# Two routed expert feed-forward layers around a selective state-space layer

A Trainium2 kernel in raw Bass, and a series of changes to it. Each change is traced through the code, then its result is given.

The kernel runs in two blocks, each with one program per engine and a barrier of all engines between the two, and it orders the programs with hand-placed semaphores. In the first block the vector engine computes the normalisation statistics of the 2048 tokens and routes them. GpSimd then gathers their rows in 23 tiles of 128, the tensor engine applies the chosen expert's weights, and GpSimd scatters the results into `x_rows`. The second block reloads `x_rows` into `x_tok`, runs convolution, projections and a state recurrence over `B_diag` and `c_rows`, and then repeats the expert layer into `out`. Ring buffers such as `xs_sb` (10 slots) and `ys_sb` (4 slots) have a semaphore per slot, and `pool_chain` and `chain` make an engine wait for its own last instruction.

## The inputs

The reference program's inputs, by name, type and shape:

~~~text
L0_attn_x: float32 [2, 1024, 128]
L0_attn_W_in: float32 [128, 512]
L0_attn_conv_w: float32 [256, 4]
L0_attn_conv_b: float32 [256]
L0_attn_W_x: float32 [256, 96]
L0_attn_W_dt: float32 [64, 256]
L0_attn_b_dt: float32 [256]
L0_attn_A_log: float32 [256, 16]
L0_attn_D_skip: float32 [256]
L0_attn_W_out: float32 [256, 128]
L0_attn_ln_g: float32 [128]
L0_attn_ln_b: float32 [128]
L0_ffn_router_w: float32 [128, 8]
L0_ffn_router_b: float32 [8]
L0_ffn_w1: float32 [8, 128, 1024]
L0_ffn_w2: float32 [8, 512, 128]
~~~

## The kernel

This version passes the check below. Parts that the changes do not touch are left out, as marked.

~~~python
from contextlib import ExitStack
import concourse.bass as bass
from concourse import mybir
ALU = mybir.AluOpType
ACT = mybir.ActivationFunctionType
AX = mybir.AxisListType
F32 = mybir.dt.float32
BF16 = mybir.dt.bfloat16
I32 = mybir.dt.int32
U32 = mybir.dt.uint32
P = 128
EPS = 1e-5
GROUP = 4
def macaron_kernel(nc, x_in, W_in, conv_w, conv_b, W_x, W_dt, b_dt, A_log, D_skip, W_out, ln_g, ln_b,
                   router_w, router_b, w1, w2, out):
    B, L, D = x_in.shape
    N = B * L
    NT = N // P
    NG = NT // GROUP
    E = router_w.shape[1]
    F = w2.shape[1]
    FC = F // P
    DI = W_out.shape[0]
    NH = DI // P
    S = A_log.shape[1]
    TAPS = conv_w.shape[1]
    R = W_dt.shape[0]
    BC = R + 2 * S
    CH = 512
    NC = N // CH
    CPB = L // CH
    SLOT_TILES = (N + E * (P - 1)) // P
    PAD = TAPS - 1
    LOG_P = P.bit_length() - 1
    M_LOADS = 9 + 2 * NH
    RW = D + 4
    PROB, RSTD, SHIFT = D, D + 1, D + 2
    XS_RING, AHEAD, YS_RING = 10, 8, 4
    W1_RING, NORM_RING, TURN_RING, U_RING = 3, 4, 3, 3
    LAG = 2
    EARLY_EXPERTS = 5
    FULL = N // P
    BIG = float(1 << 30)
    ds = bass.ds
    assert D == P and NH == 2 and E == 8 and 2 * S == 32 and SLOT_TILES % 2 == 1
    with ExitStack() as ctx:
        def sb(name, shape, dt=F32):
            return ctx.enter_context(nc.sbuf_tensor(name, shape, dt))
        def sem(name):
            return ctx.enter_context(nc.semaphore(name))
        token_rows = nc.dram_tensor("token_rows", (N, RW), F32).ap()
        c_rows = nc.dram_tensor("c_rows", (S, N), F32).ap()
        x_rows = nc.dram_tensor("x_rows", (N, D), F32).ap()
        B_diag = nc.dram_tensor("B_diag", (B, S, 2, P * P), F32).ap()
# ... lines 55 to 80 left out
        conv_w_sb = sb("conv_w_sb", [P, NH, TAPS])
        conv_b_sb = sb("conv_b_sb", [P, NH])
        D_skip_sb = sb("D_skip_sb", [P, NH])
        D_diag = sb("D_diag", [P, NH, P])
        A_sb = sb("A_sb", [P, NH, S])
        neg_A = sb("neg_A", [P, NH * S])
        ln_g_sb = sb("ln_g_sb", [P, D])
        ln_b_sb = sb("ln_b_sb", [P, D])
        x_tok = sb("x_tok", [P, NT, RW])
        xn_tok = sb("xn_tok", [P, NT * D])
        xnT = sb("xnT", [P, N])
        stats = sb("stats", [P, NT, 6])
        mean_sum = sb("mean_sum", [P, NT])
        mean_diff = sb("mean_diff", [P, NT])
        spread = sb("spread", [P, NT])
        std = sb("std", [P, NT])
        var_sb = sb("var_sb", [P, NT])
        eps_sb = sb("eps_sb", [P, 1])
        rstd_try = sb("rstd_try", [P, NT])
        rstd_fix = sb("rstd_fix", [P, NT])
        o_sum = sb("o_sum", [P, NT])
        o_rstd = sb("o_rstd", [P, NT])
        W_mean = sb("W_mean", [P, NH])
        rstd, shift = x_tok[:, :, RSTD], x_tok[:, :, SHIFT]
        logits = sb("logits", [P, NT, E])
        top_logit = sb("top_logit", [P, NT])
# ... lines 107 to 130 left out
        H_RING, DECAY_RING, SCALED_RING = 4, 4, 2
        C_RING, HC_RING = 3, 3
        TB = L // P
        ACT_TILES, DIAG_TILES, DIAG_RING = TB - 2, 2, 4
        assert (C_RING + HC_RING + CPB) * L == E * 2 * F and CPB == B == NH == 2
        phase = sb("phase", [P, NH * B * (PAD + L) + 16 * CH])
        def carve(*shapes):
            views, at = [], 0
# ... lines 139 to 150 left out
        xs_sb, xsn_sb, xsT_sb, w1_tile, gate_sb, u_sb, ys_sb, lanes, tiles1, tiles2 = carve(
            (P, XS_RING, RW), (P, NORM_RING, D), (P, TURN_RING, P), (P, W1_RING, 2 * F), (P, 2, F), (P, U_RING, F),
            (P, YS_RING, D),
            (P, NT * P // 2), (P, NT * SLOT_TILES // 2), (P, NT * 2 * SLOT_TILES // 2))
        at_lane = lanes.bitcast(BF16).rearrange("p (i m k) -> p i m k", m=P, k=2)
# ... lines 156 to 174 left out
        psum = ctx.enter_context(nc.psum_tensor("psum", [P, 8, 512], F32))
# ... lines 176 to 186 left out
        def norm_sems(tag):
            return {n: sem(f"{tag}_{n}") for n in (
                "var_ready", "std_ready", "shift_ready", "xn_even", "xn_odd")}
# ... lines 190 to 204 left out
        FF = [ffn_sems("ffn0", 0), ffn_sems("ffn1", 1)]
        FF[0].update({n: sem(f"ffn0_{n}") for n in ("router_psum", "router_ready")})
        M = {n: sem(f"m_{n}") for n in (
# ... lines 208 to 219 left out
        def x_row(j):
            return x_tok[:, j, 0:D]
        def norm_variance(dve, s, src, arrives, tiles):
            for j in range(tiles.start, tiles.stop):
                if arrives and j % GROUP == 0:
                    signal, count = arrives[j // GROUP]
                    dve.wait_ge(signal, count)
                last = nc.vector.bn_stats(stats[:, j, :], src(j))
            norm_spread(dve, s, last, tiles)
# ... lines 229 to 237 left out
        def norm_shift(s, tiles):
            nc.vector.scalar_tensor_tensor(out=shift[:, tiles], in0=mean_sum[:, tiles], scalar=-0.5,
                                           in1=rstd[:, tiles], op0=ALU.mult, op1=ALU.mult
                                           ).then_inc(s["shift_ready"], 1)
        def norm_rstd(dve, s, tiles, turn):
            fix, guess, variance = rstd_fix[:, tiles], rstd_try[:, tiles], var_sb[:, tiles]
            dve.wait_ge(s["var_ready"], turn)
            nc.vector.tensor_scalar(variance, spread[:, tiles], 1.0 / D, EPS, ALU.mult, ALU.add)
            dve.wait_ge(s["std_ready"], turn)
            chain(dve, nc.vector.reciprocal(guess, std[:, tiles]))
            chain(dve, nc.vector.scalar_tensor_tensor(out=fix, in0=guess, scalar=-0.5, in1=guess, op0=ALU.mult,
                                                      op1=ALU.mult))
# ... lines 250 to 252 left out
        ALL = slice(0, NT)
        def norm_statistics(dve, s, src, arrives):
            norm_variance(dve, s, src, arrives, ALL)
            norm_rstd(dve, s, ALL, 1)
        def normalise_vector(s, src, j):
            nc.vector.tensor_scalar(xn_tok[:, j * D:(j + 1) * D], src(j), x_tok[:, j, RSTD:RSTD + 1],
                                    x_tok[:, j, SHIFT:SHIFT + 1], ALU.mult, ALU.add).then_inc(s["xn_even"], 1)
        def normalise_scalar(s, src, j):
            nc.scalar.activation(xn_tok[:, j * D:(j + 1) * D], src(j), ACT.Identity, bias=x_tok[:, j, SHIFT:SHIFT + 1],
                                 scale=x_tok[:, j, RSTD:RSTD + 1]).then_inc(s["xn_odd"], 1)
        def deviation(act, s, tiles=ALL, turn=1):
            act.wait_ge(s["var_ready"], turn)
            nc.scalar.activation(std[:, tiles], spread[:, tiles], ACT.Sqrt, bias=eps_sb[:, 0:1], scale=1.0 / D
                                 ).then_inc(s["std_ready"], 1)
        def chain(dve, instruction):
            dve_count[0] += 1
            instruction.then_inc(dve_step, 1)
            dve.wait_ge(dve_step, dve_count[0])
        def keep_warm(count, bank):
            for _ in range(count):
                nc.tensor.matmul(psum[:, bank, 0:P], ident[:], ident[:], start=True, stop=True)
        def pool_chain(pool, instruction):
            pool_count[0] += 1
            instruction.then_inc(pool_step, 1)
            pool.wait_ge(pool_step, pool_count[0])
        by_token = "(j p) d -> p j d"
        def wait_scattered(sp, f):
            for k in range(YS_RING):
                sp.wait_ge(f["ys_stored"][k], f["ys_before"][k] + 16 * ((SLOT_TILES - 1 - k) // YS_RING + 1))
        def store_rows(sp, f):
            sp.wait_ge(f["row_ready"], 1)
            for g in range(0, NG, 2):
                store_group(nc.sync, f, g)
        def store_group(engine, f, g):
            engine.dma_start(token_rows[g * CH:(g + 1) * CH, :].rearrange(by_token, p=P),
                             x_tok[:, g * GROUP:(g + 1) * GROUP, :]).then_inc(f["row_stored"], 16)
        def ys_bank(t):
            return psum[:, 6 - t % 2, 0:D]
        def xsT_bank(t):
            return psum[:, 7 - 3 * (t % 2), 0:P]
        def ffn_gpsimd(pool, f, into):
            def gather(t):
                if t == FULL:
                    pool.wait_ge(f["token_row_ready"], 2)
                if t >= XS_RING:
                    pool.wait_ge(f["ys_ready"], t - XS_RING + 1)
                nc.gpsimd.indirect_dma_start(xs_sb[:, t % XS_RING, :], None, token_rows,
                                             bass.IndirectOffsetOnAxis(ap=token_row[:, t:t + 1], axis=0)
                                             ).then_inc(f["xs_loaded"][t % XS_RING], 16)
            def scatter(t):
                pool.wait_ge(f["ys_ready"], t + 1)
                nc.gpsimd.indirect_dma_start(into, bass.IndirectOffsetOnAxis(ap=token_row[:, t:t + 1], axis=0),
                                             ys_sb[:, t % YS_RING, :], None).then_inc(f["ys_stored"][t % YS_RING], 16)
            pool.wait_ge(f["row_stored"], 16 * NG)
            pool.wait_ge(f["token_row_ready"], 1)
            for t in range(AHEAD):
                gather(t)
            for t in range(SLOT_TILES):
                if t + AHEAD < SLOT_TILES:
                    gather(t + AHEAD)
                scatter(t)
        def ffn_vector(dve, f, arrives):
            dve.wait_ge(loaded_small, 32)
            dve.wait_ge(consts_ready, 1)
            dve.wait_ge(f["logits_psum"], NT)
            per_token = [P, NT, E]
            top = top_logit[:].unsqueeze(2).broadcast_to(per_token)
            chain(dve, nc.vector.tensor_tensor(logits[:], psum[:, 4, 0:NT * E].rearrange("p (j e) -> p j e", e=E),
                                               rstd.unsqueeze(2).broadcast_to(per_token), ALU.mult))
            norm_shift(f, ALL)
            chain(dve, nc.vector.tensor_tensor(logits[:], logits[:],
                                               router_b_sb[:].unsqueeze(1).broadcast_to(per_token), ALU.add))
            chain(dve, nc.vector.tensor_reduce(top_logit[:], logits[:], AX.X, ALU.max))
            sub = nc.vector.tensor_tensor(logits[:], logits[:], top, ALU.subtract)
# ... lines 327 to 337 left out
            dve.wait_ge(f["shift_ready"], 1)
            nc.vector.tensor_scalar(x_tok[:, :, PROB], expo_sum[:], 0.5, None, ALU.mult).then_inc(f["row_ready"], 1)
            dve.wait_ge(f["prefix_psum"], 2)
            before_less_tile, of_tile = psum[:, 5, 0:E * NT], psum[:, 6, 0:E * NT]
# ... lines 342 to 351 left out
            chain(dve, nc.vector.tensor_tensor(slot_of[:], slot_of[:], chosen[:], ALU.mult))
            with nc.allow_low_precision(reason="a slot is a whole number below 4096"):
                chain(dve, nc.vector.tensor_reduce(slot[:], slot_of[:].rearrange("p e j -> p j e"), AX.X, ALU.add))
            nc.vector.tensor_scalar(slot_parts_i[:, 0, :], slot[:], LOG_P, None, ALU.arith_shift_right)
            chain(dve, nc.vector.tensor_scalar(slot_parts_i[:, 1, :], slot[:], P - 1, None, ALU.bitwise_and))
            chain(dve, nc.vector.tensor_copy(slot_parts[:], slot_parts_i[:]))
            def by_pairs(row, n):
                return row.rearrange("p (i k) -> p i k", k=2).unsqueeze(2).broadcast_to([P, row.shape[1] // 2, n, 2])
# ... lines 360 to 363 left out
            nc.vector.tensor_tensor(at_tile[:, 1], at_one[:], by_pairs(token_tile[:], SLOT_TILES),
                                    ALU.mult).then_inc(f["at_tile_ready"], 1)
            for g in range(NG):
                pairs = slice(g * GROUP // 2, (g + 1) * GROUP // 2)
                nc.vector.tensor_tensor(at_lane[:, pairs], by_pairs(slot_parts[:, 1, g * GROUP:(g + 1) * GROUP], P),
                                        lane_number[:].unsqueeze(1).broadcast_to([P, GROUP // 2, P, 2]),
                                        ALU.is_equal).then_inc(f["at_lane_ready"], 1)
            first, rest = slice(0, FULL), slice(FULL, SLOT_TILES)
            again = slice(0, SLOT_TILES - FULL)
            past = past_row[:].unsqueeze(1).broadcast_to([P, SLOT_TILES, E])
            chain(dve, nc.vector.tensor_tensor(tile_past[:], past,
# ... lines 375 to 395 left out
            def pick(t):
                e = nc.vector.value_load(tile_expert[0:1, t:t + 1], min_val=0, max_val=E - 1)
                if arrives:
                    dve.wait_ge(experts_landed, e + 1)
                if t >= W1_RING:
                    dve.wait_ge(f["h_g"], t - W1_RING + 1)
# ... lines 402 to 410 left out
            def give(t):
                dve.wait_ge(f["ys_psum"], t + 1)
                dve.wait_ge(f["xs_loaded"][t % XS_RING], f["xs_before"][t % XS_RING] + 16 * (t // XS_RING + 1))
                if t >= YS_RING:
                    dve.wait_ge(f["ys_stored"][t % YS_RING], f["ys_before"][t % YS_RING] + 16 * (t // YS_RING))
                nc.vector.scalar_tensor_tensor(out=ys_sb[:, t % YS_RING, :], in0=ys_bank(t),
                                               scalar=xs_sb[:, t % XS_RING, PROB:PROB + 1],
# ... lines 418 to 434 left out
        def ffn_scalar(act, f, centred):
# ... lines 436 to 439 left out
            for g in range(NG):
                act.wait_ge(f["xT_psum"], g + 1)
                nc.scalar.copy(xnT[:, g * CH:(g + 1) * CH], psum[:, g, :]).then_inc(f["xT_ready"], 1)
            if centred:
                act.wait_ge(consts_ready, 1)
# ... lines 445 to 452 left out
            def norm(t):
                act.wait_ge(f["xs_loaded"][t % XS_RING], f["xs_before"][t % XS_RING] + 16 * (t // XS_RING + 1))
                if t >= NORM_RING:
                    act.wait_ge(f["xsT_psum"], t - NORM_RING + 1)
# ... lines 457 to 459 left out
            def turn(t):
                act.wait_ge(f["xsT_psum"], t + 1)
                if t >= TURN_RING:
                    act.wait_ge(f["h_g"], t - TURN_RING + 1)
                nc.scalar.copy(xsT_sb[:, t % TURN_RING, :], xsT_bank(t)).then_inc(f["xsT_ready"], 1)
            def silu(t):
                act.wait_ge(f["h_a"], t + 1)
                if t >= 2:
                    act.wait_ge(f["u_ready"], t - 1)
                nc.scalar.activation(gate_sb[:, t % 2, :], psum[:, 2 * (t % 2), :], ACT.Silu).then_inc(f["gate_ready"], 1)
# ... lines 470 to 481 left out
        def ffn_tensor(pe, f, arrives):
# ... lines 483 to 495 left out
            def score(g):
                pe.wait_ge(f["xT_ready"], g + 1)
                if arrives and g == 0:
                    pe.wait_ge(f["router_ready"], 1)
                for j in range(g * GROUP, (g + 1) * GROUP):
                    nc.tensor.matmul(psum[:, 4, j * E:(j + 1) * E], xnT[:, j * P:(j + 1) * P], router_c[:],
                                     start=True, stop=True).then_inc(f["logits_psum"], 1)
            turn_x(0)
            turn_x(1)
# ... lines 505 to 521 left out
            flat = chosen[:].rearrange("p e j -> p (e j)")
            nc.tensor.matmul(psum[:, 6, 0:E * NT], ones[:], flat, start=True, stop=True).then_inc(f["prefix_psum"], 1)
            nc.tensor.matmul(psum[:, 5, 0:E * NT], before_less[:], flat, start=True, stop=True).then_inc(f["prefix_psum"], 1)
            pe.wait_ge(f["at_tile_ready"], 1)
            for j in range(NT):
# ... lines 527 to 538 left out
            def turn(t):
                pe.wait_ge(f["xsn_ready"], t + 1)
                if t >= 2:
                    pe.wait_ge(f["xsT_ready"], t - 1)
                nc.tensor.transpose(xsT_bank(t), xsn_sb[:, t % NORM_RING, :], ident[:]).then_inc(f["xsT_psum"], 1)
            def hidden(t, part):
                k = t % 2
                if part == 0:
                    pe.wait_ge(f["xsT_ready"], t + 1)
                    pe.wait_ge(f["w1_ready"], t + 1)
                if t >= 2:
                    pe.wait_ge(f["u_ready" if part else "gate_ready"], t - 1)
                for c in range(FC):
                    last = nc.tensor.matmul(psum[:, 2 * k + part, c * P:(c + 1) * P],
                                            w1_tile[:, t % W1_RING, part * F + c * P:part * F + (c + 1) * P],
                                            xsT_sb[:, t % TURN_RING, :], start=True, stop=True)
                last.then_inc(f["h_g" if part else "h_a"], 1)
            def down(t):
                e = nc.tensor.value_load(tile_expert[0:1, t:t + 1], min_val=0, max_val=E - 1)
                pe.wait_ge(f["u_ready"], t + 1)
                if t >= 2:
                    pe.wait_ge(f["ys_ready"], t - 1)
                for c in range(FC):
                    last = nc.tensor.matmul(ys_bank(t), u_sb[:, t % U_RING, c * P:(c + 1) * P],
                                            w2_sb[:, ds(e * (FC * D) + c * D, D)], start=(c == 0), stop=(c == FC - 1))
                last.then_inc(f["ys_psum"], 1)
# ... lines 565 to 567 left out
                if not t:
                    turn(1)
                hidden(t, 1)
                if t + 2 < SLOT_TILES:
                    turn(t + 2)
                if t >= LAG:
                    down(t - LAG)
            hidden(SLOT_TILES - 1, 0)
            down(SLOT_TILES - 3)
            hidden(SLOT_TILES - 1, 1)
            down(SLOT_TILES - 2)
            down(SLOT_TILES - 1)
        with nc.Block(no_gpsimd_drain=True) as block:
            @block.sync
            def _(sp):
                sp.dma_start(router_sb[:], router_w).then_inc(loaded_small, 16)
                sp.dma_start(router_b_sb[:], router_b.partition_broadcast(P)).then_inc(loaded_small, 16)
                for g in range(NG):
                    sp.dma_start(x_tok[:, g * GROUP:(g + 1) * GROUP, 0:D],
                                 x_in.rearrange("b l d -> (b l) d")[g * CH:(g + 1) * CH, :].rearrange(by_token, p=P)
                                 ).then_inc(loaded_x[g], 16)
                for e in range(E):
                    if e == EARLY_EXPERTS:
                        store_rows(sp, FF[0])
                        sp.wait_ge(loaded_w[0], 32 * EARLY_EXPERTS)
                        sp.sem_inc(experts_landed, EARLY_EXPERTS)
                        sp.wait_ge(xs_loaded[2], 16)
                    half = loaded_w[e >= EARLY_EXPERTS]
                    sp.dma_start(w1_sb[:, e * 2 * F:(e + 1) * 2 * F], w1[e]).then_inc(half, 16)
                    sp.dma_start(w2_sb[:, e * FC * D:(e + 1) * FC * D].rearrange("p (c d) -> p c d", c=FC),
                                 w2[e].rearrange("(c p) d -> p c d", p=P)).then_inc(half, 16)
                sp.wait_ge(loaded_w[1], 32 * (E - EARLY_EXPERTS))
                sp.sem_inc(experts_landed, E - EARLY_EXPERTS)
                for dst, src in (
                        (W_in_sb[:], W_in), (W_dt_sb[0:R, :], W_dt), (W_dt_sb[BC:BC + 1, :], b_dt.unsqueeze(0)),
                        (W_out_sb[:], W_out.rearrange("(h p) d -> p h d", p=P)),
                        (W_x_sb[:], W_x.rearrange("(h p) r -> p h r", p=P)),
                        (conv_w_sb[:], conv_w.rearrange("(h p) k -> p h k", p=P)),
                        (A_sb[:], A_log.rearrange("(h p) s -> p h s", p=P)),
                        *((t[:, h:h + 1], v[h * P:(h + 1) * P].unsqueeze(1)) for h in range(NH)
                          for t, v in ((conv_b_sb, conv_b), (D_skip_sb, D_skip))),
                        (ln_g_sb[:], ln_g.partition_broadcast(P)), (ln_b_sb[:], ln_b.partition_broadcast(P))):
                    sp.dma_start(dst, src).then_inc(loaded_m, 16)
                sp.wait_ge(M["zeros_ready"], 1)
                for b in range(B):
                    for half in range(2):
                        states = slice(half * S // 2, (half + 1) * S // 2)
                        sp.dma_start(B_diag[b, states].rearrange("s j (p n) -> (s j p) n", p=P).rearrange(
                            "(p r) n -> p (r n)", p=P), dt[:, 0, :]).then_inc(M["diag_clear"], 16)
            @block.gpsimd
            def _(pool):
                pool_chain(pool, nc.gpsimd.memset(ident[:], 0.0))
                nc.gpsimd.affine_select(out=ident[:], in_=ident[:], compare_op=ALU.not_equal, fill=1.0, base=0,
                                        pattern=[[-1, P]], channel_multiplier=1).then_inc(ident_ready, 1)
                pool.wait_ge(ident_ready, 1)
                nc.gpsimd.tensor_scalar(centre[:], ident[:], -1.0 / D, None, ALU.add).then_inc(centre_ready, 1)
                nc.gpsimd.memset(x_tok[:, :, SHIFT + 1:RW], 0.0)
                nc.gpsimd.memset(eps_sb[:], EPS)
                pool_chain(pool, nc.gpsimd.memset(ones[:], 1.0))
                pool_chain(pool, nc.gpsimd.affine_select(out=earlier[:], in_=ones[:], compare_op=ALU.is_ge,
                                                         fill=0.0, base=-1, pattern=[[1, P]],
                                                         channel_multiplier=-1))
                pool_chain(pool, nc.gpsimd.tensor_tensor(before_less[:], earlier[:], ones[:], ALU.subtract))
                nc.gpsimd.iota(expert_iota_i[:], [[0, NT], [1, E]], base=0, channel_multiplier=0)
                nc.gpsimd.iota(tile_base_i[:], [[P, SLOT_TILES]], base=0, channel_multiplier=0)
                lane_number_i = dt[:, 1, 0:2 * P].bitcast(I32).rearrange("p (m k) -> p m k", k=2)
                tile_number_i = dt[:, 0, 0:2 * SLOT_TILES].bitcast(I32).rearrange("p (t k) -> p t k", k=2)
                nc.gpsimd.iota(lane_number_i, [[1, P], [0, 2]], base=0, channel_multiplier=0)
                nc.gpsimd.iota(tile_number_i, [[1, SLOT_TILES], [0, 2]], base=0, channel_multiplier=0)
                nc.gpsimd.iota(token_tile_i[:], [[P, NT]], base=0, channel_multiplier=0)
                pool_chain(pool, nc.gpsimd.iota(partition_i[:], [[0, 1]], base=0, channel_multiplier=1))
                nc.gpsimd.tensor_copy(lane_number[:], lane_number_i)
                nc.gpsimd.tensor_copy(tile_number[:], tile_number_i)
                nc.gpsimd.tensor_copy(tile_base[:], tile_base_i[:])
                nc.gpsimd.tensor_copy(token_tile[:], token_tile_i[:])
                nc.gpsimd.tensor_copy(partition[:], partition_i[:])
                pool_chain(pool, nc.gpsimd.tensor_copy(expert_eighth[:], expert_iota_i[:]))
                nc.gpsimd.tensor_scalar(expert_eighth[:], expert_eighth[:], 1.0 / E, None, ALU.mult)
                nc.gpsimd.memset(minus_big[:], -BIG)
                pool_chain(pool, nc.gpsimd.memset(scan_keep[:], 1.0))
                nc.gpsimd.memset(scan_keep[:, :, 0:1], 0.0).then_inc(consts_ready, 1)
                nc.gpsimd.memset(dt[:, 0, :], 0.0).then_inc(M["zeros_ready"], 1)
                ffn_gpsimd(pool, FF[0], x_rows)
            @block.vector
            def _(dve):
                landed = [(loaded_x[g], 16) for g in range(NG)]
                norm_statistics(dve, FF[0], x_row, landed)
                ffn_vector(dve, FF[0], landed)
            @block.scalar
            def _(act):
                ffn_scalar(act, FF[0], True)
            @block.tensor
            def _(pe):
                pe.wait_ge(ident_ready, 1)
                keep_warm(8, 4)
                ffn_tensor(pe, FF[0], loaded_x)
        chunk = [slice(c * CH, (c + 1) * CH) for c in range(NC)]
        batch = [slice(b * L, (b + 1) * L) for b in range(B)]
        def two_banks(at):
            return psum[:, at:at + 2, :].rearrange("p k t -> p (k t)")
        SLOTS = 2
        dBx_bank = [two_banks(2 * (1 - slot)) for slot in range(SLOTS)]
        Y_AT = 2 * SLOTS
# ... lines 671 to 673 left out
        O_PARTS = [(0, GROUP), (GROUP, GROUP), (2 * GROUP, GROUP), (3 * GROUP, 2), (NT - 2, 2)]
        def o_rows(j, count=1):
            bank = Y_AT + 1 if j >= NT - 2 else j // GROUP
            return psum[:, bank, j % GROUP * D:(j % GROUP + count) * D]
        SKIP_BEHIND = range(8, 8 + 2 * TB, 2)
        LAST = 2
        UNITS = [(b, s, h) for b in range(B) for s in range(S) for h in range(NH)]
        PAIRS = [(b, s) for b in range(B) for s in range(S)]
        K = len(UNITS)
        KB = K // B
        def centre_W_out(dve):
            chain(dve, nc.vector.tensor_reduce(W_mean[:], W_out_sb[:], AX.X, ALU.add))
            chain(dve, nc.vector.tensor_scalar(W_mean[:], W_mean[:], 1.0 / D, None, ALU.mult))
            nc.vector.tensor_tensor(W_out_sb[:], W_out_sb[:], W_mean[:].unsqueeze(2).broadcast_to([P, NH, D]),
                                    ALU.subtract).then_inc(M["W_centred"], 1)
        EARLY_STATES = 3
        def diagonal(b, states, t):
            first = B_diag[b, states.start, t, 0:1]
            return bass.AP(first.tensor, first.offset, [[P + 1, P], [2 * P * P, states.stop - states.start], [1, 1]])
        def recurrence_sync(sp):
            def store_C(b):
                for c in range(b * CPB, (b + 1) * CPB):
                    sp.wait_ge(M["bc_ready"], c + 1)
                    sp.dma_start(c_rows[:, chunk[c]], proj_sb[R + S:BC, c, :]).then_inc(M["c_stored"][b], 16)
            def store_diagonals(b, states):
                sp.wait_ge(M["B_cols_ready"], b + 1)
                for t in range(DIAG_TILES):
                    sp.dma_start(diagonal(b, states, t), B_cols[:, b * TB + ACT_TILES + t, states],
                                 allow_slow_non_contiguous=True).then_inc(M["diag_stored"][b], 16)
            def load_diagonals(j):
                b, s = PAIRS[j]
                stores = 1 if b or s < EARLY_STATES else 2
                sp.wait_ge(M["diag_stored"][b], 16 * DIAG_TILES * stores)
                if j == 2:
                    sp.wait_ge(M["dtxT_psum"], CPB)
                if j >= DIAG_RING:
                    sp.wait_ge(M["dBx_psum"], NH * (j - DIAG_RING + 1))
                sp.dma_start(diag[j % DIAG_RING], B_diag[b, s].rearrange("j (p n) -> p j n", p=P)
                             ).then_inc(M["diag_loaded"][j % DIAG_RING], 16)
            store_C(0)
            sp.wait_ge(M["diag_clear"], 16 * 2 * B)
            store_diagonals(0, slice(0, EARLY_STATES))
            store_C(1)
            for j, (b, s) in enumerate(PAIRS):
                if j == EARLY_STATES:
                    store_diagonals(0, slice(EARLY_STATES, S))
                    store_diagonals(1, slice(0, S))
                load_diagonals(j)
                if s == 0:
                    sp.wait_ge(M["c_stored"][b], 16 * CPB)
                if j >= C_RING:
                    sp.wait_ge(M["hC_ready"], NH * (j - C_RING + 1))
                sp.dma_start(C_sb[:, j % C_RING, :], c_rows[s, batch[b]].partition_broadcast(P)
                             ).then_inc(M["C_loaded"][j % C_RING], 16)
            sp.wait_ge(M["hC_last"], LAST)
            sp.wait_ge(M["summed"], K)
            for e in range(E):
                sp.dma_start(w1_sb[:, e * 2 * F:(e + 1) * 2 * F], w1[e]).then_inc(M["w1_again"], 16)
        def recurrence_gpsimd(pool):
# ... lines 733 to 741 left out
            for b in range(B):
                rows = x_tok[:, batch_tiles[b], 0:D]
                nc.gpsimd.tensor_tensor(rows, rows, ln_b_sb[:].unsqueeze(1).broadcast_to([P, TB, D]),
                                        ALU.add).then_inc(M["x_plus_b"], 1)
            pool.wait_ge(M["x_plus_b"], B)
        def soft(c):
            return soft_early[:, c] if c < CPB else soft_late[:, c - CPB]
        def rounded(c):
            nc.vector.wait_ge(M["soft_exp_ready"], c + 1)
            nc.vector.tensor_scalar(log_err[:, c], soft(c), 1.0, -1.0, ALU.add, ALU.add).then_inc(M["round_ready"], 1)
        def lifted(c):
            nc.scalar.wait_ge(M["soft_exp_ready"], c + 1)
            nc.scalar.activation(log_err[:, c], soft(c), ACT.Identity, bias=1.0).then_inc(M["lifted"], 1)
        def times_x(engine, c):
            engine.tensor_tensor(soft(c), dt[:, :, chunk[c]], xc[:, :, chunk[c]], ALU.mult
                                    ).then_inc(M["dtx_ready"], 1)
        def exponential(c):
            nc.scalar.wait_ge(M["soft_abs_ready"], c + 1)
            nc.scalar.activation(soft(c), soft(c), ACT.Exp, scale=-1.0).then_inc(M["soft_exp_ready"], 1)
        def logarithm(c):
            nc.scalar.wait_ge(M["soft_exp_ready"], c + 1)
            nc.scalar.activation(dt[:, :, chunk[c]], soft(c), ACT.Ln, bias=1.0).then_inc(M["soft_ln_ready"], 1)
        def hold_turned(c, turned):
            nc.scalar.wait_ge(M["dtxT_psum"], c + 1)
            nc.scalar.copy(dtxT[:, c * GROUP:(c + 1) * GROUP, :].rearrange("p j m -> p (j m)"), turned
                           ).then_inc(M["dtxT_ready"], 1)
        def hold_B(b, turned):
            nc.scalar.wait_ge(M["B_cols_psum"], b + 1)
            nc.scalar.copy(B_cols[:, b * TB:(b + 1) * TB, :],
                           turned[:, 0:TB * 2 * S].rearrange("p (j r) -> p j r", r=2 * S)[:, :, 0:S]
                           ).then_inc(M["B_cols_ready"], 1)
        def turn_B(b, turned):
            nc.tensor.wait_ge(M["bc_ready"], CPB * (b + 1))
            for j in range(TB):
                c, q = divmod(b * TB + j, GROUP)
                last = nc.tensor.transpose(turned[:, j * 2 * S:(j + 1) * 2 * S],
                                           proj_sb[R:BC, c, q * P:(q + 1) * P], ident[R:BC, R:BC])
            last.then_inc(M["B_cols_psum"], 1)
        def turn_dtx(c, turned):
            nc.tensor.wait_ge(M["dtx_ready"], c + 1)
            for j in range(GROUP):
                for h in range(NH):
                    at = (j * NH + h) * P
                    last = nc.tensor.transpose(turned[:, at:at + P], soft(c)[:, h, j * P:(j + 1) * P], ident[:])
            last.then_inc(M["dtxT_psum"], 1)
        def recurrence_vector(dve):
            def gate(g):
                b, q = divmod(g, CPB)
                dve.wait_ge(M["summed"], KB * (b + 1))
                rows = silu_z[:, g * GROUP:(g + 1) * GROUP, :].rearrange("p j m -> p (j m)")
                nc.vector.tensor_tensor(rows, y_bank[q], rows, ALU.mult).then_inc(M["yz_ready"], 1)
# ... lines 793 to 840 left out
            def row_stats(tiles):
                for j in tiles:
                    dve.wait_ge(M["x_ready"], j + 1)
                    last = nc.vector.bn_stats(stats[:, j, :], x_row(j))
                return last
# ... lines 846 to 880 left out
            def hold_yzT(g):
                act.wait_ge(M["yzT_psum"], g + 1)
                nc.scalar.copy(yzT[:, :, chunk[g]].rearrange("p h (j t) -> p j h t", t=P),
                               yzT_bank[g].rearrange("p (j h t) -> p j h t", j=GROUP, h=NH)
                               ).then_inc(M["yzT_ready"], 1)
            def squares(part):
                first, count = O_PARTS[part]
                act.wait_ge(M["o_psum"], part + 1)
                for j in range(first, first + count):
                    nc.scalar.activation(dt[:, 0, j * D:(j + 1) * D], o_rows(j), ACT.Square,
                                         accum_out=o_sum[:, j:j + 1]).then_inc(M["o_squared"], 1)
            def o_deviation(b):
                act.wait_ge(M["o_squared"], TB * (b + 1))
                nc.scalar.activation(std[:, batch_tiles[b]], o_sum[:, batch_tiles[b]], ACT.Sqrt, bias=eps_sb[:, 0:1],
                                     scale=1.0 / D).then_inc(M["o_std_ready"], 1)
# ... lines 896 to 925 left out
        def recurrence_tensor(pe):
# ... lines 927 to 946 left out
            def y_at(t, h):
                return psum[:, Y_AT + t // 2, (t % 2) * NH * P + h * P:(t % 2) * NH * P + (h + 1) * P]
# ... lines 949 to 960 left out
            def skip(b, t):
                for h in range(NH):
                    nc.tensor.matmul(y_at(t, h), xc[:, h, b * L + t * P:b * L + (t + 1) * P], D_diag[:, h, :],
                                     start=False, stop=False)
# ... lines 965 to 1022 left out
            project(1)
            turn_yz(2)
            turn_yz(3)
            project(2)
            project(3)
            ffn_tensor(pe, FF[1], None)
        v_banks = [psum[:, 2 * ((c + 1) % NC):2 * ((c + 1) % NC) + NH, :] for c in range(NC)]
        B_bank = [psum[:, 1, :], psum[:, 2, :]]
        turned_bank = [v_banks[c].rearrange("p h t -> p (h t)") for c in (0, 1, 2, 1)]
        XN_VECTOR, XN_SCALAR = (0, 2, 3, 5, 7), (1, 4, 6)
        HALF = NT // B
        batch_tiles = [slice(b * HALF, (b + 1) * HALF) for b in range(B)]
        with nc.Block(no_gpsimd_drain=True) as block:
            @block.sync
            def _(sp):
                wait_scattered(sp, FF[0])
                for g in range(NG):
                    sp.dma_start(x_tok[:, g * GROUP:(g + 1) * GROUP, 0:D],
                                 x_rows[g * CH:(g + 1) * CH, :].rearrange(by_token, p=P)
                                 ).then_inc(x_back[g], 16)
                recurrence_sync(sp)
                store_rows(sp, FF[1])
                wait_scattered(sp, FF[1])
            @block.gpsimd
            def _(pool):
                nc.gpsimd.memset(W_dt_sb[R:BC, :], 0.0).then_inc(M["pads_clear"], 1)
                pool.wait_ge(M["pads_clear"], 1)
                nc.gpsimd.memset(xc_pre[:, :, :, 0:PAD], 0.0).then_inc(M["pads_clear"], 1)
                pool.wait_ge(M["pads_clear"], 2)
                pool.wait_ge(M["z_psum"], NC)
                nc.gpsimd.memset(proj_sb[BC:BC + 1, :, :], 1.0).then_inc(M["pads_clear"], 1)
                pool.wait_ge(M["pads_clear"], 3)
                for c in range(CPB, NC):
                    pool.wait_ge(M["dt_ready"], c + 1)
                    times_x(nc.gpsimd, c)
                recurrence_gpsimd(pool)
                ffn_gpsimd(pool, FF[1], out.rearrange("b l d -> (b l) d"))
            @block.vector
            def _(dve):
                dve.wait_ge(loaded_m, 16 * M_LOADS)
                centre_W_out(dve)
                landed = [(x_back[g], 16) for g in range(NG)]
                norm_variance(dve, M["norm"], x_row, landed, batch_tiles[0])
                norm_rstd(dve, M["norm"], batch_tiles[0], 1)
# ... lines 1067 to 1074 left out
                for c in range(NC):
                    b, q = divmod(c, CPB)
                    for tap in range(TAPS):
                        for h in range(NH):
                            shifted = xc_pre[:, h, b, q * CH + tap:q * CH + tap + CH]
                            w = conv_w_sb[:, h, tap:tap + 1]
                            if tap == 0:
# ... lines 1082 to 1090 left out
                def error(c):
                    dve.wait_ge(M["round_ready"], c + 1)
                    nc.vector.tensor_tensor(log_err[:, c], soft(c), log_err[:, c], ALU.subtract
                                            ).then_inc(M["dve_err_ready"], 1)
                def error_below(c):
                    dve.wait_ge(M["lifted"], c - CPB + 1)
                    nc.vector.scalar_tensor_tensor(out=log_err[:, c], in0=log_err[:, c], scalar=-1.0, in1=soft(c),
                                                   op0=ALU.add, op1=ALU.subtract).then_inc(M["dve_err_ready"], 1)
                def give_back(c):
                    dve.wait_ge(M["soft_ln_ready"], c + 1)
                    dve.wait_ge(M["dve_err_ready"], c + 1)
                    nc.vector.tensor_tensor(dt[:, :, chunk[c]], dt[:, :, chunk[c]], log_err[:, c],
                                            ALU.add if c < CPB else ALU.subtract).then_inc(M["dve_log_ready"], 1)
                def delta(c):
                    dve.wait_ge(M["dve_log_ready"], c + 1)
                    nc.vector.scalar_tensor_tensor(out=dt[:, :, chunk[c]], in0=v_banks[c], scalar=0.0,
                                                   in1=dt[:, :, chunk[c]], op0=ALU.max, op1=ALU.add
                                                   ).then_inc(M["dt_ready"], 1)
                for h in range(NH):
# ... lines 1110 to 1130 left out
            def _(act):
                act.wait_ge(loaded_m, 16 * M_LOADS)
                def evacuate(g):
                    act.wait_ge(M["norm"]["xnT_psum"], g + 1)
                    nc.scalar.copy(xnT[:, g * CH:(g + 1) * CH], psum[:, NG + g, :]).then_inc(M["norm"]["xnT_ready"], 1)
                def hold(c, halves=1):
                    b, q = divmod(c, CPB)
# ... lines 1138 to 1143 left out
                def silu_gate(c):
                    act.wait_ge(M["z_psum"], c + 1)
                    nc.scalar.activation(silu_z[:, c * GROUP:(c + 1) * GROUP, :].rearrange("p j m -> p (j m)"),
                                         two_banks(NG + 2 * (c % 2)),
                                         ACT.Silu).then_inc(M["silu_z_ready"], 1)
                def silu_conv(c):
                    act.wait_ge(M["conv_step"], NH * TAPS * (c + 1))
                    nc.scalar.activation(xc[:, :, chunk[c]], xc[:, :, chunk[c]], ACT.Silu).then_inc(M["xc_ready"], 1)
                def ranks(c):
                    act.wait_ge(M["proj_psum"], c + 1)
                    nc.scalar.copy(proj_sb[0:BC, c, :], psum[0:BC, c % 2, :]).then_inc(M["bc_ready"], 1)
                def magnitude(c):
                    act.wait_ge(M["v_psum"], c + 1)
                    nc.scalar.activation(soft(c), v_banks[c], ACT.Abs).then_inc(M["soft_abs_ready"], 1)
# ... lines 1158 to 1207 left out
            def _(pe):
# ... lines 1209 to 1218 left out
                def inner(c):
# ... lines 1220 to 1222 left out
                    for h in range(NH):
                        nc.tensor.matmul(psum[:, 2 * (c % 2) + h, :], W_in_sb[:, h * P:(h + 1) * P],
                                         xnT[:, chunk[c]], start=True, stop=True).then_inc(M["xc_psum"], 1)
                def gates(c):
                    pe.wait_ge(M["norm"]["xnT_ready"], max(c, 1 + 2 * (c % 2)) + 1)
# ... lines 1228 to 1282 left out
_NAMES = ["attn_x", "attn_W_in", "attn_conv_w", "attn_conv_b", "attn_W_x", "attn_W_dt", "attn_b_dt", "attn_A_log",
          "attn_D_skip", "attn_W_out", "attn_ln_g", "attn_ln_b", "ffn_router_w", "ffn_router_b", "ffn_w1", "ffn_w2"]
def kernel(**inputs):
# ... lines 1286 to 1290 left out
    for name in _NAMES:
        a = np.ascontiguousarray(inputs["L0_" + name])
        arrays[name] = a
        args.append(nc.dram_tensor(name, a.shape, mybir.dt.from_np(a.dtype), kind="ExternalInput").ap())
    shape = inputs["L0_attn_x"].shape
    args.append(nc.dram_tensor("out", shape, F32, kind="ExternalOutput").ap())
# ... lines 1297 to 1300 left out
~~~

## The check

Each version is built for the chip and then run in the instruction-level simulator with its race detector on. The run must end, and the outputs must be finite and agree with the reference within bounds. A version can fail by a data race (a PSUM bank conflict among them), a semaphore race, a deadlock, NaN or inf, wrong values, a read of memory that it has not written, or a refusal by the build. The simulator fills memory that was never written with NaN and refuses most reads of bytes that still belong to an earlier tile.

## Change 1, to the kernel above

~~~diff
--- before.py
+++ after.py
@@ -39,6 +39,7 @@
     W1_RING, NORM_RING, TURN_RING, U_RING = 3, 4, 3, 3
     LAG = 2
     EARLY_EXPERTS = 5
+    LATE_BEHIND = (2, 5, 8)
     FULL = N // P
     BIG = float(1 << 30)
     ds = bass.ds
@@ -597,7 +598,7 @@
                     sp.dma_start(w2_sb[:, e * FC * D:(e + 1) * FC * D].rearrange("p (c d) -> p c d", c=FC),
                                  w2[e].rearrange("(c p) d -> p c d", p=P)).then_inc(half, 16)
                 sp.wait_ge(loaded_w[1], 32 * (E - EARLY_EXPERTS))
-                sp.sem_inc(experts_landed, E - EARLY_EXPERTS)
+                sp.sem_inc(experts_landed, 1)
                 for dst, src in (
                         (W_in_sb[:], W_in), (W_dt_sb[0:R, :], W_dt), (W_dt_sb[BC:BC + 1, :], b_dt.unsqueeze(0)),
                         (W_out_sb[:], W_out.rearrange("(h p) d -> p h d", p=P)),
@@ -760,6 +761,8 @@
             nc.scalar.activation(soft(c), soft(c), ACT.Exp, scale=-1.0).then_inc(M["soft_exp_ready"], 1)
         def logarithm(c):
             nc.scalar.wait_ge(M["soft_exp_ready"], c + 1)
+            if c == 0:
+                nc.scalar.wait_ge(M["diag_clear"], 16 * 2 * B)
             nc.scalar.activation(dt[:, :, chunk[c]], soft(c), ACT.Ln, bias=1.0).then_inc(M["soft_ln_ready"], 1)
         def hold_turned(c, turned):
             nc.scalar.wait_ge(M["dtxT_psum"], c + 1)
@@ -1035,16 +1038,18 @@
         with nc.Block(no_gpsimd_drain=True) as block:
             @block.sync
             def _(sp):
-                wait_scattered(sp, FF[0])
-                for g in range(NG):
-                    sp.dma_start(x_tok[:, g * GROUP:(g + 1) * GROUP, 0:D],
-                                 x_rows[g * CH:(g + 1) * CH, :].rearrange(by_token, p=P)
-                                 ).then_inc(x_back[g], 16)
+                sp.wait_ge(M["zeros_ready"], 1)
+                for b in range(B):
+                    for half in range(2):
+                        states = slice(half * S // 2, (half + 1) * S // 2)
+                        sp.dma_start(B_diag[b, states].rearrange("s j (p n) -> (s j p) n", p=P).rearrange(
+                            "(p r) n -> p (r n)", p=P), dt[:, 0, :]).then_inc(M["diag_clear"], 16)
                 recurrence_sync(sp)
                 store_rows(sp, FF[1])
                 wait_scattered(sp, FF[1])
             @block.gpsimd
             def _(pool):
+                pool.wait_ge(M["zeros_ready"], 1)
                 nc.gpsimd.memset(W_dt_sb[R:BC, :], 0.0).then_inc(M["pads_clear"], 1)
                 pool.wait_ge(M["pads_clear"], 1)
                 nc.gpsimd.memset(xc_pre[:, :, :, 0:PAD], 0.0).then_inc(M["pads_clear"], 1)
~~~

The change replaces the second block's scatter wait and `x_tok` reload with `B_diag` clearing stores, lowers the last `experts_landed` increment to 1, and adds waits on `zeros_ready` and `diag_clear`. Two things are to be checked: whether each `x_back[g]` still reaches the 16 that the vector engine's `landed` list names, and whether `experts_landed` reaches every `e + 1` that `pick` awaits.

`landed = [(x_back[g], 16) for g in range(NG)]` makes the second block's vector program wait for 16 on each `x_back[g]`. The removed loads were the ones ending in `.then_inc(x_back[g], 16)`; the stores in their place raise `diag_clear`. These counts stay at 0, which is a fault, but it lies behind the barrier between the blocks.

In the first block `experts_landed` receives `EARLY_EXPERTS` = 5 and then 1, a total of 6. `pick` waits for `e + 1`, which is 7 for expert 6 and 8 for expert 7. At the first tile of either expert the vector engine stops, and the sync program has nothing more to add. The tensor engine then stops in `hidden` at `w1_ready`, whose next count belongs to that `pick`. The scalar engine stops in `silu` at `h_a`, which `hidden` raises. GpSimd stops at `ys_ready`, which follows the vector engine's `give`. The sync engine reaches the end of its program and waits at the barrier for the other four. All five stand still.

Verdict: it deadlocks.

Result: the version deadlocked.

~~~text
DeadlockException: Deadlock detected!
simulate(): machine quiescent with 5 timeline(s) still parked — deadlock:
  Core 0: DVE is stuck at I-800 (EventSemaphore, just before kernel.py:403): experts_landed (Sem107) is 6 and must be >= 7. Everything found on this core that adds to it has run; SP I-81 (EventSemaphore, just before kernel.py:611) is the last in program order.
  Core 0: ACT is stuck at I-1223 (EventSemaphore, just before kernel.py:470): ffn0_h_a (Sem153) is 14 and must be >= 15. PE I-2102 (Matmult, kernel.py:553) would add 1, but comes 4 instructions after I-2098, where PE is stuck; 8 more instructions would add to it.
[cut]
~~~

## Change 2, to the kernel above

~~~diff
--- before.py
+++ after.py
@@ -577,7 +577,7 @@
             hidden(SLOT_TILES - 1, 1)
             down(SLOT_TILES - 2)
             down(SLOT_TILES - 1)
-        with nc.Block(no_gpsimd_drain=True) as block:
+        with nc.Block() as block:
             @block.sync
             def _(sp):
                 sp.dma_start(router_sb[:], router_w).then_inc(loaded_small, 16)
@@ -614,6 +614,11 @@
                         states = slice(half * S // 2, (half + 1) * S // 2)
                         sp.dma_start(B_diag[b, states].rearrange("s j (p n) -> (s j p) n", p=P).rearrange(
                             "(p r) n -> p (r n)", p=P), dt[:, 0, :]).then_inc(M["diag_clear"], 16)
+                wait_scattered(sp, FF[0])
+                for g in range(NG):
+                    sp.dma_start(x_tok[:, g * GROUP:(g + 1) * GROUP, 0:D],
+                                 x_rows[g * CH:(g + 1) * CH, :].rearrange(by_token, p=P)
+                                 ).then_inc(x_back[g], 16)
             @block.gpsimd
             def _(pool):
                 pool_chain(pool, nc.gpsimd.memset(ident[:], 0.0))
~~~

The change drops `no_gpsimd_drain=True` from the first block and adds `wait_scattered(sp, FF[0])` and the `x_tok` reload there, keeping the second block's copy of both. Two things are to be checked: whether a wait for 16 on `x_back[g]` covers every reload that writes the rows read after it, and whether first-block accesses to `x_tok[:, :, 0:D]` are ordered before the added reload.

Each `x_back[g]` now has two loads of 16, one at the end of the first sync program and one at the start of the second. Both write `x_tok[:, g * GROUP:(g + 1) * GROUP, 0:D]`. Between the two loads for `g` = 0 the sync engine waits only for `ys_stored`, at counts of 96, 96, 96 and 80 already reached, and passes the block boundary. Nothing there waits for `x_back[0]`. The Trainium skill's page "DMA: Bandwidth & Descriptors" states that two transfers on one engine and queue are not ordered, and that only the full completion count shows landed data. The second write of these rows is therefore unordered against the first.

The vector engine's wait for 16 can also be filled by a mixture of both loads.

First-block accesses do precede the added reload: GpSimd awaits `row_stored` at 64 before gathering, and the sync engine awaits all 23 scatters. The break is between the two reloads.

Verdict: it fails with a data race.

Result: the version failed with a data race.

~~~text
RaceCondition: Single-core race (core 0)
WRITE(x_tok) without proper synchronization with prior op WRITE(x_tok) that updates x_back0 to 16, but this WRITE only waited on x_back0 >= 0. Both are SDMA packets (numbered per (queue, engine) ring, over the whole run, in the order their producers registered them): prior is packets on HWDGE queue of SP (qSPDynamicHW) engines 0,1,2,3,4,5,6,7,8,9,10,11,12,13,14,15 (#41 on engine 0); current is packets on HWDGE queue of SP (qSPDynamicHW) engines 0,1,2,3,4,5,6,7,8,9,10,11,12,13,14,15 (#45 on engine 0): same ring (engine 0), but no packet from #41 up to (not including) #45 carries DMB or WB, and  [cut]
[cut]
~~~

## Change 3, to the kernel above

~~~diff
--- before.py
+++ after.py
@@ -577,7 +577,7 @@
             hidden(SLOT_TILES - 1, 1)
             down(SLOT_TILES - 2)
             down(SLOT_TILES - 1)
-        with nc.Block(no_gpsimd_drain=True) as block:
+        with nc.Block() as block:
             @block.sync
             def _(sp):
                 sp.dma_start(router_sb[:], router_w).then_inc(loaded_small, 16)
@@ -614,6 +614,11 @@
                         states = slice(half * S // 2, (half + 1) * S // 2)
                         sp.dma_start(B_diag[b, states].rearrange("s j (p n) -> (s j p) n", p=P).rearrange(
                             "(p r) n -> p (r n)", p=P), dt[:, 0, :]).then_inc(M["diag_clear"], 16)
+                wait_scattered(sp, FF[0])
+                for g in range(NG):
+                    sp.dma_start(x_tok[:, g * GROUP:(g + 1) * GROUP, 0:D],
+                                 x_rows[g * CH:(g + 1) * CH, :].rearrange(by_token, p=P)
+                                 ).then_inc(x_back[g], 16)
             @block.gpsimd
             def _(pool):
                 pool_chain(pool, nc.gpsimd.memset(ident[:], 0.0))
@@ -1032,14 +1037,9 @@
         XN_VECTOR, XN_SCALAR = (0, 2, 3, 5, 7), (1, 4, 6)
         HALF = NT // B
         batch_tiles = [slice(b * HALF, (b + 1) * HALF) for b in range(B)]
-        with nc.Block(no_gpsimd_drain=True) as block:
+        with nc.Block() as block:
             @block.sync
             def _(sp):
-                wait_scattered(sp, FF[0])
-                for g in range(NG):
-                    sp.dma_start(x_tok[:, g * GROUP:(g + 1) * GROUP, 0:D],
-                                 x_rows[g * CH:(g + 1) * CH, :].rearrange(by_token, p=P)
-                                 ).then_inc(x_back[g], 16)
                 recurrence_sync(sp)
                 store_rows(sp, FF[1])
                 wait_scattered(sp, FF[1])
~~~

The change moves `wait_scattered(sp, FF[0])` and the `x_tok` reload from the second block's sync program to the end of the first's, and drops `no_gpsimd_drain=True` from both blocks. Two things are to be checked: whether every first-block access to `x_tok[:, :, 0:D]` is ordered before the reload, and whether second-block readers of those rows still wait for `x_back[g]` to count their load.

In the first block the rows are loaded under `loaded_x[g]`, read by `bn_stats` ahead of `var_ready`, transposed ahead of `xT_psum`, and stored by `store_group`. The vector engine raises `row_ready` after its waits for `std_ready` and for `logits_psum` at `NT`, so the reads are over. GpSimd starts gathering at `row_stored` = 64, when all four stores have landed. Scatters follow through `ys_ready`, and the reload follows 6 + 6 + 6 + 5 = 23 of them. Each access thus comes before the reload. GpSimd's waits, `row_stored`, `token_row_ready` and `ys_ready`, need nothing from the sync engine's new tail, so no circle arises.

In the second block `norm_variance` still takes `landed`, and at `j % GROUP == 0` it waits for 16 on `x_back[j // GROUP]`. One load adds exactly 16 to each, so the count means that the whole group has landed. `normalise_vector` and `normalise_scalar` need the `RSTD` and `SHIFT` columns computed from those statistics; the reload writes only `0:D` and leaves these columns alone. The two drains only add waiting.

Verdict: it passes the check.

Result: the version passed the check.

## Change 4, on top of change 3

This one passes the check and is taken as given; a later change starts from it.

~~~diff
--- before.py
+++ after.py
@@ -276,9 +276,9 @@
             instruction.then_inc(pool_step, 1)
             pool.wait_ge(pool_step, pool_count[0])
         by_token = "(j p) d -> p j d"
-        def wait_scattered(sp, f):
+        def wait_scattered(engine, f):
             for k in range(YS_RING):
-                sp.wait_ge(f["ys_stored"][k], f["ys_before"][k] + 16 * ((SLOT_TILES - 1 - k) // YS_RING + 1))
+                engine.wait_ge(f["ys_stored"][k], f["ys_before"][k] + 16 * ((SLOT_TILES - 1 - k) // YS_RING + 1))
         def store_rows(sp, f):
             sp.wait_ge(f["row_ready"], 1)
             for g in range(0, NG, 2):
~~~

## Change 5, on top of change 4

~~~diff
--- before.py
+++ after.py
@@ -311,6 +311,7 @@
                 if t + AHEAD < SLOT_TILES:
                     gather(t + AHEAD)
                 scatter(t)
+            wait_scattered(pool, f)
         def ffn_vector(dve, f, arrives):
             dve.wait_ge(loaded_small, 32)
             dve.wait_ge(consts_ready, 1)
@@ -577,7 +578,7 @@
             hidden(SLOT_TILES - 1, 1)
             down(SLOT_TILES - 2)
             down(SLOT_TILES - 1)
-        with nc.Block() as block:
+        with nc.Block(no_gpsimd_drain=True) as block:
             @block.sync
             def _(sp):
                 sp.dma_start(router_sb[:], router_w).then_inc(loaded_small, 16)
~~~

The change ends `ffn_gpsimd` with `wait_scattered(pool, f)` and restores `no_gpsimd_drain=True` on the first block. Two things are to be checked: whether the scatters issued for `FF[0]` and `FF[1]` bring each `ys_stored[k]` to the count that GpSimd now awaits, and whether all GpSimd work of the first block that the second depends on is covered by semaphore waits without the drain.

`ffn_gpsimd` issues 23 scatters, and tile `t` adds 16 to `ys_stored[t % YS_RING]`. Tiles 0 to 22 give 6, 6, 6 and 5 scatters, or 96, 96, 96 and 80. `wait_scattered` asks for `ys_before[k]` plus 16 * ((22 - k) // 4 + 1), a second term equal to those four numbers, and the sync programs already await that sum for `FF[0]` and `FF[1]`. Every gather and scatter is issued before the new wait, so no engine needs anything that GpSimd would issue behind it. Both waits are reached.

Without the drain, the constants are covered by `consts_ready`: by the Trainium skill's page "GPSIMD Engine Reference", each core takes its shares in order, so the last fill's completion includes the earlier ones. The fill of `dt[:, 0, :]` raises `zeros_ready`, which the sync engine awaits before it clears `B_diag`. `norm` and `give` await `xs_loaded` for the gathers. The scatters, which read `ys_sb` and write `x_rows`, are awaited by GpSimd and, before the reload, by the sync engine.

Verdict: it passes the check.

Result: the version passed the check.

## Change 6, to the kernel above

~~~diff
--- before.py
+++ after.py
@@ -39,6 +39,7 @@
     W1_RING, NORM_RING, TURN_RING, U_RING = 3, 4, 3, 3
     LAG = 2
     EARLY_EXPERTS = 5
+    LATE_BEHIND = (2, 5, 8)
     FULL = N // P
     BIG = float(1 << 30)
     ds = bass.ds
@@ -591,13 +592,17 @@
                         store_rows(sp, FF[0])
                         sp.wait_ge(loaded_w[0], 32 * EARLY_EXPERTS)
                         sp.sem_inc(experts_landed, EARLY_EXPERTS)
-                        sp.wait_ge(xs_loaded[2], 16)
+                    if e > EARLY_EXPERTS:
+                        sp.wait_ge(loaded_w[1], 32 * (e - EARLY_EXPERTS))
+                        sp.sem_inc(experts_landed, 1)
+                    if e >= EARLY_EXPERTS:
+                        sp.wait_ge(xs_loaded[LATE_BEHIND[e - EARLY_EXPERTS]], 16)
                     half = loaded_w[e >= EARLY_EXPERTS]
                     sp.dma_start(w1_sb[:, e * 2 * F:(e + 1) * 2 * F], w1[e]).then_inc(half, 16)
                     sp.dma_start(w2_sb[:, e * FC * D:(e + 1) * FC * D].rearrange("p (c d) -> p c d", c=FC),
                                  w2[e].rearrange("(c p) d -> p c d", p=P)).then_inc(half, 16)
                 sp.wait_ge(loaded_w[1], 32 * (E - EARLY_EXPERTS))
-                sp.sem_inc(experts_landed, E - EARLY_EXPERTS)
+                sp.sem_inc(experts_landed, 1)
                 for dst, src in (
                         (W_in_sb[:], W_in), (W_dt_sb[0:R, :], W_dt), (W_dt_sb[BC:BC + 1, :], b_dt.unsqueeze(0)),
                         (W_out_sb[:], W_out.rearrange("(h p) d -> p h d", p=P)),
@@ -760,6 +765,8 @@
             nc.scalar.activation(soft(c), soft(c), ACT.Exp, scale=-1.0).then_inc(M["soft_exp_ready"], 1)
         def logarithm(c):
             nc.scalar.wait_ge(M["soft_exp_ready"], c + 1)
+            if c == 0:
+                nc.scalar.wait_ge(M["diag_clear"], 16 * 2 * B)
             nc.scalar.activation(dt[:, :, chunk[c]], soft(c), ACT.Ln, bias=1.0).then_inc(M["soft_ln_ready"], 1)
         def hold_turned(c, turned):
             nc.scalar.wait_ge(M["dtxT_psum"], c + 1)
@@ -1035,16 +1042,18 @@
         with nc.Block(no_gpsimd_drain=True) as block:
             @block.sync
             def _(sp):
-                wait_scattered(sp, FF[0])
-                for g in range(NG):
-                    sp.dma_start(x_tok[:, g * GROUP:(g + 1) * GROUP, 0:D],
-                                 x_rows[g * CH:(g + 1) * CH, :].rearrange(by_token, p=P)
-                                 ).then_inc(x_back[g], 16)
+                sp.wait_ge(M["zeros_ready"], 1)
+                for b in range(B):
+                    for half in range(2):
+                        states = slice(half * S // 2, (half + 1) * S // 2)
+                        sp.dma_start(B_diag[b, states].rearrange("s j (p n) -> (s j p) n", p=P).rearrange(
+                            "(p r) n -> p (r n)", p=P), dt[:, 0, :]).then_inc(M["diag_clear"], 16)
                 recurrence_sync(sp)
                 store_rows(sp, FF[1])
                 wait_scattered(sp, FF[1])
             @block.gpsimd
             def _(pool):
+                pool.wait_ge(M["zeros_ready"], 1)
                 nc.gpsimd.memset(W_dt_sb[R:BC, :], 0.0).then_inc(M["pads_clear"], 1)
                 pool.wait_ge(M["pads_clear"], 1)
                 nc.gpsimd.memset(xc_pre[:, :, :, 0:PAD], 0.0).then_inc(M["pads_clear"], 1)
~~~

The change loads late experts one at a time behind `LATE_BEHIND` waits, replaces the second block's scatter wait and `x_tok` reload with `B_diag` clearing stores, and adds `zeros_ready` and `diag_clear` waits. Two things are to be checked: whether each `x_back[g]` still reaches the 16 the vector engine awaits, and whether a `diag_clear` count of `16 * 2 * B` covers every clearing store.

The removed loads carried `.then_inc(x_back[g], 16)`, and the stores that replace them raise `diag_clear`. The second block's `landed` list still makes `norm_variance` wait for 16 on each `x_back[g]`, so these counts stay at 0 and the vector engine would never pass.

`diag_clear` has four clearing stores of 16 in the first block and now the same four in the second: 128 in all, against the 64 of `16 * 2 * B`. When the second set starts, its only wait is `zeros_ready` at 1, long satisfied. Nothing between the sets waits for `diag_clear`, and the Trainium skill's page "DMA: Bandwidth & Descriptors" says that sharing a queue does not order two transfers. The first repeated store thus writes `B_diag` unordered against the earlier clear of the same states. Both write zeros, yet 64 can be reached while a repeat is in flight, and it can then erase diagonals from `store_diagonals`.

This break is met first: the repeat is issued as the block opens, while the missing `x_back` shows only once all engines stand still.

Verdict: it fails with a data race.

Result: the version failed with a data race.

~~~text
RaceCondition: Single-core race (core 0)
WRITE(B_diag) without proper synchronization with prior op WRITE(B_diag) that updates m_diag_clear to 16, but this WRITE only waited on m_diag_clear >= 0. Both are SDMA packets (numbered per (queue, engine) ring, over the whole run, in the order their producers registered them): prior is packets on HWDGE queue of SP (qSPDynamicHW) engines 0,1,2,3,4,5,6,7,8,9,10,11,12,13,14,15 (#37 on engine 0); current is packets on HWDGE queue of SP (qSPDynamicHW) engines 0,1,2,3,4,5,6,7,8,9,10,11,12,13,14,15 (#41 on engine 0): same ring (engine 0), but no packet from #37 up to (not including) #41 carries DMB [cut]
[cut]
~~~
